# A change to a kernel

A Trainium2 kernel in raw Bass. Each change is traced through the code before it is run; then its result is given, and at the end why.

## The inputs

From the reference program:

~~~python
kernel_name = 'mk_conv_seq_d2_conv_nhwc64_0f0246'
~~~

The reference program's inputs, by name, type and shape:

~~~text
x: float32 [8, 256, 256, 64]
L0_conv_qkv_w: float32 [192, 64]
L0_conv_qkv_b: float32 [192]
L0_conv_proj_w: float32 [64, 64]
L0_conv_proj_b: float32 [64]
L0_conv_logit_scale: float32 [4, 1, 1]
L0_conv_cpb_w1: float32 [512, 2]
L0_conv_cpb_b1: float32 [512]
L0_conv_cpb_w2: float32 [4, 512]
L0_conv_norm1_g: float32 [64]
L0_conv_norm1_b: float32 [64]
L0_conv_norm2_g: float32 [64]
L0_conv_norm2_b: float32 [64]
L0_conv_fc1_w: float32 [256, 64]
L0_conv_fc1_b: float32 [256]
L0_conv_fc2_w: float32 [64, 256]
L0_conv_fc2_b: float32 [64]
L1_conv_w_real: float32 [64, 128, 128]
L1_conv_w_imag: float32 [64, 128, 128]
~~~

## The kernel

This version passes the check below. Parts that the changes do not touch are left out, as marked.

~~~python
from collections import namedtuple
from contextlib import ExitStack
import numpy as np
import concourse.bass as bass
from concourse import mybir
F32 = mybir.dt.float32
ALU = mybir.AluOpType
ACT = mybir.ActivationFunctionType
AX = mybir.AxisListType
P = 128
C = 64
HEADS, HD = 4, 16
WIN = 4
HID = 256
ROWS = 16
CPS = 8
# ... lines 17 to 23 stand in the diff
MODES = 128
T = 256
Group = namedtuple("Group", "s off")
def shape_constants():
    ax = np.arange(-(WIN - 1), WIN, dtype=np.float32)
    t = np.stack(np.meshgrid(ax, ax, indexing="ij"), axis=-1)
# ... lines 30 to 34 left out
    for p in range(P):
        qi, qj = (p % 32) // CPS, p % CPS
        for m in range(32):
            ki, kj = m // CPS, m % CPS
# ... lines 39 to 58 left out
def swin_then_fourier(nc, x, qkv_wt, qkv_b, v_b, proj_wt, proj_b, logit_scale, cpb_w1t, cpb_b1, cpb_w2t,
                      n1g, n1b, n2g, n2b, fc1_wt, fc1_b, fc2_wt, fc2_b, w_real, w_imag,
                      coords, pick, dft, inverse, average, out, y, mix):
    B, H, W, _ = x.shape
    NS = B * H // ROWS
    G = NS * GPS
    BL1, NCH = out.shape[0], C
    HALF = W // 2
    GC = HALF // GPS
    xr = x.rearrange("b h w c -> (b h) w c")
    yr = y.rearrange("b h c w -> (b h) c w")
    with ExitStack() as ctx:
# ... lines 71 to 74 left out
        ps = ctx.enter_context(nc.psum_tensor("ps", [P, 8, 512], F32))
        arena = sb("arena", 2 * T * C)
        used = [0]
        def carve(cols):
            a = used[0]
            used[0] += cols
            assert used[0] <= 2 * T * C
            return arena[:, a:a + cols]
        ident = carve(P)
        wqkv = carve(2 * 3 * C).rearrange("p (a n) -> p a n", a=2)
        wproj = carve(C)
        w1 = carve(2 * HID).rearrange("p (a n) -> p a n", a=2)
        b1 = carve(2)
        w2 = carve(2 * C).rearrange("p (k n) -> p k n", k=2)
        bqk = carve(2 * C)
# ... lines 90 to 96 stand in the diff
        cb1 = carve(4)
        cw2 = carve(4 * HEADS).rearrange("p (k h) -> p k h", k=4)
        hid = carve(4 * RELS).rearrange("p (k r) -> p k r", k=4)
        table = carve(HEADS)
# ... lines 101 to 107 stand in the diff
        qkn = carve(SLOTS * 2 * P).rearrange("p (s k h d) -> p s k h d", s=SLOTS, k=2, h=HEADS)
        qkT = carve(SLOTS * 2 * P).rearrange("p (s k n) -> p s k n", s=SLOTS, k=2)
        vpad = [sb(f"vpad{i}", SLOTS * P)[:, :].rearrange("p (s h d) -> p s h d", s=SLOTS, h=HEADS)
                for i in range(4)]
        prob = carve(HEADS * SLOTS * 32).rearrange("p (h s m) -> p h s m", h=HEADS, s=SLOTS)
        mx, sm, rs = (carve(HEADS * SLOTS) for _ in range(3))
        probT = carve(HEADS * SLOTS * 32).rearrange("p (h s n) -> p h s n", h=HEADS, s=SLOTS)
# ... lines 115 to 121 stand in the diff
        h2 = carve(SC)
        yo = carve(SC)
        ystripe = carve(ROWS * HALF).rearrange("p (r q n) -> p r q n", r=ROWS, q=GPS)
        NB = 4
        dftm, invm, avgm = sb("dftm", 1024), sb("invm", 512), sb("avgm", 512)
        wri = [sb(f"wri{i}", 2 * P) for i in range(2)]
# ... lines 128 to 130 left out
        orow = arena[:, :].rearrange("p (k n c) -> p k n c", k=2, c=C)
        att = ps[:, 0:4, :]
        S = att[:, :, 0:256].rearrange("p h (s m) -> p h s m", m=32)
        PV = att[:, :, 256:512].rearrange("p g (s n) -> p g s n", n=32)
        mmb = [ps[:, 4, :], ps[:, 5, :]]
        acc, tr = ps[:, 6, :], ps[:, 7, :]
        consts, made, set_up = sem("consts"), sem("made"), sem("set_up")
        made_id, pick_made = sem("made_id"), sem("pick_made")
        x_in = [sem("x_in0"), sem("x_in1")]
        xT_ps, xT_sb = sem("xT_ps"), sem("xT_sb")
        qkv_ps, qkv_sb = sem("qkv_ps"), sem("qkv_sb")
        squared, summed = sem("squared"), sem("summed")
        rooted, factor = sem("rooted"), sem("factor")
        qk_norm, v_put, xo_put = sem("qk_norm"), sem("v_put"), sem("xo_put")
        qkT_ps, qkT_sb = sem("qkT_ps"), sem("qkT_sb")
        S_ps, biased, maxed, shifted = sem("S_ps"), sem("biased"), sem("maxed"), sem("shifted")
        exped, prob_sum, probs, probT_sb = sem("exped"), sem("prob_sum"), sem("probs"), sem("probT_sb")
        pv_ps, oT_sb, proj_ps = sem("pv_ps"), sem("oT_sb"), sem("proj_ps")
        ln1_d, ln1_sq, ln1_ss, ln1_rt, ln1_n = (sem(f"ln1_{n}") for n in ("d", "sq", "ss", "rt", "n"))
        ln2_d, ln2_sq, ln2_ss, ln2_rt, ln2_n = (sem(f"ln2_{n}") for n in ("d", "sq", "ss", "rt", "n"))
        x1_sb, x1T_ps, x1T_sb = sem("x1_sb"), sem("x1T_ps"), sem("x1T_sb")
        fc1_ps, gelued, fc2_ps = sem("fc1_ps"), sem("gelued"), sem("fc2_ps")
        y_sb, yT_ps, yT_sb, y_out = sem("y_sb"), sem("yT_ps"), sem("yT_sb"), sem("y_out")
        w_in = [sem("w_in0"), sem("w_in1")]
        v_ps, v_sb, m_ps, m_sb = sem("v_ps"), sem("v_sb"), sem("m_ps"), sem("m_sb")
        m_out = [sem(f"m_out{i}") for i in range(NB)]
        ch_in = [sem(f"ch_in{i}") for i in range(NB)]
        o_ps, o_act, o_dve, rows_out = sem("o_ps"), sem("o_act"), sem("o_dve"), sem("rows_out")
        def there(g):
            return not isinstance(g.s, int) or 0 <= g.s * GPS + g.off < G
        def need(eng, s, per, g, n):
# ... lines 162 to 175 stand in the diff
        def slots(t):
            return t.rearrange("p (s c) -> p s c", s=SLOTS)
        def per_slot(t):
            return t.unsqueeze(2).to_broadcast([P, SLOTS, C])
        consts_in = 16 * 30
        block = ctx.enter_context(nc.Block())
        @block.sync
        def _(sp):
            n = [0]
            def const(dst, src):
                n[0] += 1
                sp.dma_start(dst, src).then_inc(consts, 16)
            sp.wait_ge(set_up, 7)
            for a in range(2):
                const(wqkv[a * C:a * C + C, a, :], qkv_wt)
                const(w1[a * C:a * C + C, a, :], fc1_wt)
            for h in range(HEADS):
                const(wproj[32 * h:32 * h + HD, :], proj_wt[h * HD:h * HD + HD, :])
            const(wproj[HD:HD + 1, :], proj_b)
# ... lines 195 to 197 left out
            const(bqk[:, 0:C], qkv_b[0, 0:C].partition_broadcast(P))
            for h in range(HEADS):
                const(bvcol[32 * h:32 * h + HD, :], v_b[h * HD:h * HD + HD, :])
            for dst, src in ((g1, n1g), (o1, n1b), (g2, n2g), (o2, n2b), (b2, fc2_b)):
                const(dst, src[0, :].partition_broadcast(P))
# ... lines 203 to 211 left out
            def mix_loads(c2, j, first):
                if not first:
                    sp.wait_ge(v_ps, c2 * 2 + (j - 1))
                sp.dma_start(wri[j][:, 0:P], w_real[bass.ds(c2 * 2 + j, 1)].rearrange("a m k -> (a m) k")).then_inc(w_in[j], 16)
                sp.dma_start(wri[j][:, P:2 * P], w_imag[bass.ds(c2 * 2 + j, 1)].rearrange("a m k -> (a m) k")).then_inc(w_in[j], 16)
            def mix_store(c2, j):
                sp.wait_ge(m_sb, c2 * 2 + j + 1)
                sp.dma_start(mix[bass.ds(c2 * 2 + j, 1)].rearrange("a p n -> (a p) n"), amat[j][:, :]).then_inc(m_out[j], 16)
            mix_loads(0, 0, True)
            mix_loads(0, 1, True)
            with sp.Fori(1, NCH // 2) as c2:
# ... lines 223 to 228 left out
            def load_x(g):
                par = g.off % 2
                q = g.off % GPS
                need(sp, xT_ps, 1, Group(g.s, g.off - 2), 1)
                need(sp, xo_put, 1, Group(g.s, g.off - 2), 1)
                src = xr[bass.ds(g.s * ROWS, ROWS)] if g.off < GPS else xr[bass.ds((g.s + 1) * ROWS, ROWS)]
                for sl in range(SLOTS):
                    c0 = (sl % 2) * HALF + q * GC + (sl // 2) * CPS
                    sp.dma_start(xin[par][:, sl, :], src[:, c0:c0 + CPS, :]).then_inc(x_in[par], 16)
            def store_y(s):
                need(sp, yT_sb, 1, Group(s, GPS - 1), 1)
                for a in range(2):
                    sp.dma_start(
                        yr[bass.ds(s * ROWS, ROWS), :, a * HALF:(a + 1) * HALF].rearrange("r c n -> c r n"),
                        ystripe[a * C:(a + 1) * C].rearrange("p r q n -> p r (q n)")).then_inc(y_out, 16)
            load_x(Group(0, 0))
            load_x(Group(0, 1))
            def step(s, k):
# ... lines 247 to 265 stand in the diff
            def channel_in(b, cq, j, before):
                if before is not None:
                    sp.wait_ge(o_ps, before)
                c = cq * NB + j
                sp.dma_start(amat[j][:, :], mix[bass.ds(c, 1)].rearrange("a p n -> (a p) n")).then_inc(ch_in[j], 16)
                sp.dma_start(xch[j][:, :].rearrange("p (k n) -> p k n", k=2),
                             y[b].rearrange("(k t) c n -> t k c n", k=2)[:, :, bass.ds(c, 1), :].rearrange("t k c n -> t k (c n)")).then_inc(ch_in[j], 16)
            for b in range(BL1):
                for j in range(NB):
                    channel_in(b, 0, j, b * NCH + j + 1 - NB if b else None)
                with sp.Fori(1, NCH // NB) as cq:
# ... lines 277 to 279 left out
        def _(pe):
            mm = pe.matmul
            pe.wait_ge(consts, consts_in)
            for k in range(4):
                mm(acc[:, k * RELS:(k + 1) * RELS], cw1[0:2, k * P:(k + 1) * P], cco[0:2, :],
                   start=True, stop=True).then_inc(made, 1)
            pe.wait_ge(set_up, 8)
            for k in range(4):
                ins = mm(tr[0:RELS, 0:HEADS], hid[:, k, :], cw2[:, k, :], start=(k == 0), stop=(k == 3))
            ins.then_inc(made, 1)
            pe.wait_ge(set_up, 10)
            for m in range(32):
                ins = mm(acc.rearrange("p (m h) -> p m h", h=HEADS)[:, m, :], picks[0:RELS + 1, m, :],
                         table[0:RELS + 1, :], start=True, stop=True)
            ins.then_inc(made, 1)
            pe.wait_ge(made_id, 12)
            mm(tr[:, 0:C], pickb, wproj, start=True, stop=True).then_inc(made, 1)
            def mix_step(c2, j, first):
# ... lines 298 to 300 left out
                mm(mmb[j], wri[j][:, 0:P], dftm[:, 0:512], start=True, stop=False)
                mm(mmb[j], wri[j][:, P:2 * P], dftm[:, 512:1024], start=False, stop=True).then_inc(v_ps, 1)
            def mix_step2(c2, j, first):
# ... lines 304 to 306 left out
                for k in range(2):
                    for r in range(2):
                        ins = mm(ps[:, j, k * T:(k + 1) * T], vri[j][:, r * T + k * P:r * T + (k + 1) * P],
                                 invm[:, r * T:(r + 1) * T], start=(r == 0), stop=(r == 1))
                ins.then_inc(m_ps, 1)
# ... lines 312 to 315 left out
            with pe.Fori(1, NCH // 2) as c2:
                for j in range(2):
                    mix_step(c2, j, False)
                for j in range(2):
                    mix_step2(c2, j, False)
            pe.wait_ge(m_sb, NCH)
# ... lines 322 to 339 stand in the diff
                                     qkT[32 * h:32 * h + HD, sl, 0, 32 * g:32 * g + 32],
                                     qkT[32 * h:32 * h + HD, sl, 1, 32 * g:32 * g + 32],
                                     start=True, stop=True, tile_position=(32 * h, 32 * g))
# ... lines 343 to 353 stand in the diff
                                     probT[32 * g:32 * g + 32, h, sl, :], start=True, stop=True,
# ... lines 355 to 446 stand in the diff
                if not first:
                    pe.wait_ge(o_dve if j % 2 else o_act, cq * 2 + (b * (NCH // 2) + j // 2 - 1))
                for k in range(2):
                    for r in range(2):
                        ins = mm(ps[:, j, k * T:(k + 1) * T], amat[j][:, r * T + k * P:r * T + (k + 1) * P],
                                 xch[j][:, r * T:(r + 1) * T], start=(r == 0), stop=(r == 1))
                ins.then_inc(o_ps, 1)
            for b in range(BL1):
                for j in range(NB):
                    channel(b, 0, j, b == 0)
                with pe.Fori(1, NCH // NB) as cq:
# ... lines 458 to 460 left out
        def _(act):
# ... lines 462 to 466 left out
            f(scale, scale, ACT.Exp).then_inc(set_up, 1)
            def mix_step(c2, j, first):
                act.wait_ge(v_ps, c2 * 2 + j + 1)
                if not first:
                    act.wait_ge(m_ps, c2 * 2 + (j - 1))
                f(vri[j][:, :], mmb[j], ACT.Copy).then_inc(v_sb, 1)
            for j in range(2):
                mix_step(0, j, True)
            with act.Fori(1, NCH // 2) as c2:
# ... lines 476 to 482 stand in the diff
                    need(act, ssd, 1, prev, 1)
                    f(nsq[kk], nd[kk], ACT.Square).then_inc(sqd, 1)
                def norm_root(g, kk, ssd, rtd, nn, prev):
# ... lines 486 to 534 stand in the diff
                f(orow[:, :, :, bass.ds(cq * NB + j, 1)].rearrange("p k n c -> p (k n) c"),
                  ps[:, j, :].unsqueeze(2), ACT.Copy).then_inc(o_act, 1)
            act.wait_ge(y_out, 32 * NS)
            for b in range(BL1):
                if b:
                    act.wait_ge(rows_out, 64 * b)
                with act.Fori(0, NCH // NB) as cq:
# ... lines 542 to 552 left out
        def _(dve):
            tt, ts = dve.tensor_tensor, dve.tensor_scalar
            dve.memset(wqkv, 0.0).then_inc(set_up, 1)
            dve.memset(wproj, 0.0).then_inc(set_up, 1)
            dve.memset(w1, 0.0).then_inc(set_up, 1)
            dve.memset(bqk, 0.0).then_inc(set_up, 1)
            dve.memset(bvcol, 0.0).then_inc(set_up, 1)
            dve.memset(table, OFF / 16).then_inc(set_up, 1)
            dve.memset(eps, 1e-5).then_inc(set_up, 1)
            dve.wait_ge(consts, consts_in)
            dve.wait_ge(made, 4)
            for k in range(4):
                ins = ts(hid[:, k, :], acc[:, k * RELS:(k + 1) * RELS], cb1[:, k:k + 1], 0.0, ALU.add, ALU.max)
            ins.then_inc(set_up, 1)
            dve.wait_ge(made, 5)
            dve.wait_ge(set_up, 8)
            dve.tensor_copy(table[0:RELS, :], tr[0:RELS, 0:HEADS]).then_inc(set_up, 1)
            dve.wait_ge(made, 6)
            ts(relb.rearrange("p h m -> p m h"), acc[:, 0:P].rearrange("p (m h) -> p m h", h=HEADS),
               16.0, None, ALU.mult).then_inc(set_up, 1)
# ... lines 573 to 576 left out
            dve.tensor_copy(wproj2, tr[:, 0:C]).then_inc(set_up, 1)
            def mix_step(c2, j, first):
                dve.wait_ge(m_ps, c2 * 2 + j + 1)
                if not first:
                    dve.wait_ge(m_out[j], c2 * 16)
                tt(amat[j][:, :], ps[:, j, :], avgm[:, :], ALU.add).then_inc(m_sb, 1)
            for j in range(2):
                mix_step(0, j, True)
            with dve.Fori(1, NCH // 2) as c2:
                for j in range(2):
# ... lines 587 to 633 stand in the diff
                    dve.tensor_reduce(ss, sq.rearrange("p (n d) -> p n d", d=HD), AX.X, ALU.add).then_inc(summed, 1)
# ... lines 635 to 650 stand in the diff
                    dve.reciprocal(rn, rt).then_inc(factor, 1)
# ... lines 652 to 674 stand in the diff
                dve.tensor_copy(orow[:, :, :, bass.ds(cq * NB + j, 1)].rearrange("p k n c -> p (k n) c"),
                                ps[:, j, :].unsqueeze(2)).then_inc(o_dve, 1)
            dve.wait_ge(y_out, 32 * NS)
            for b in range(BL1):
                if b:
                    dve.wait_ge(rows_out, 64 * b)
                with dve.Fori(0, NCH // NB) as cq:
# ... lines 682 to 684 left out
        def _(pool):
            tt = pool.tensor_tensor
            pool.memset(ident, 0.0).then_inc(made_id, 1)
            pool.wait_ge(made_id, 1)
            pool.affine_select(out=ident, in_=ident, compare_op=ALU.not_equal, fill=1.0, base=0,
                               pattern=[[-1, P]], channel_multiplier=1).then_inc(made_id, 1)
            pool.memset(qkn, 0.0).then_inc(made_id, 1)
            for v in vpad:
                pool.memset(v, 0.0).then_inc(made_id, 1)
            pool.wait_ge(made_id, 7)
            for v in vpad:
                pool.memset(v[:, :, :, HD:HD + 1], 1.0).then_inc(made_id, 1)
            pool.wait_ge(made_id, 11)
            pool.wait_ge(consts, consts_in)
            pool.tensor_copy(pickb, ident).then_inc(pick_made, 1)
# ... lines 700 to 738 stand in the diff
    t = lambda n: np.ascontiguousarray(np.asarray(inputs[L0 + n]).T)
    row = lambda n: np.asarray(inputs[L0 + n]).reshape(1, -1)
    cols = lambda n: np.ascontiguousarray(np.asarray(inputs[L0 + n]).reshape(-1, P).T)
    a = {"x": np.asarray(inputs["x"]), "qkv_wt": t("qkv_w"), "qkv_b": row("qkv_b"),
         "v_b": np.asarray(inputs[L0 + "qkv_b"])[2 * C:].reshape(-1, 1), "proj_wt": t("proj_w"),
         "proj_b": row("proj_b"), "logit_scale": np.asarray(inputs[L0 + "logit_scale"]).reshape(-1),
         "cpb_w1t": t("cpb_w1"), "cpb_b1": cols("cpb_b1"), "cpb_w2t": t("cpb_w2"),
         "n1g": row("norm1_g"), "n1b": row("norm1_b"), "n2g": row("norm2_g"), "n2b": row("norm2_b"),
         "fc1_wt": t("fc1_w"), "fc1_b": cols("fc1_b"), "fc2_wt": t("fc2_w"), "fc2_b": row("fc2_b"),
# ... lines 748 to 750 left out
def kernel(**inputs):
# ... lines 752 to 762 left out
    args.append(nc.dram_tensor("mix", (C, P, 2 * T), F32, kind="Internal").ap())
# ... lines 764 to 766 left out
~~~

## The check

Each version is built for the chip and then run in the instruction-level simulator with its race detector on. The run must end, and the outputs must be finite and agree with the reference within bounds. A version can fail by a data race, a semaphore race, a deadlock, NaN or inf, wrong values, a read of memory that it has not written, or a refusal by the build. The simulator fills memory that was never written with NaN and refuses most reads of bytes that still belong to an earlier tile.

## Change 1, to the kernel above

~~~diff
--- before.py
+++ after.py
@@ -17,7 +17,8 @@
 SLOTS = 8
 PAIRS = SLOTS // 2
 GPS = 4
-LAG = 4
+LAG = 5
+PEEL = 2
 OFF = -30000.0
 RELS = (2 * WIN - 1) ** 2
 KERNEL = 25
@@ -90,7 +91,7 @@
         bvcol, pickb, wproj2 = carve(1), carve(P), carve(C)
         g1, o1, g2, o2, b2 = (carve(C) for _ in range(5))
         scale = carve(HEADS)
-        eps, warm = carve(1), carve(1)
+        eps, warm = carve(1), carve(3)
         relb = carve(HEADS * 32).rearrange("p (h m) -> p h m", h=HEADS)
         picks = carve(32 * P).rearrange("p (m q) -> p m q", m=32)
         cw1, cco = carve(512), carve(RELS)
@@ -101,7 +102,7 @@
         SC = SLOTS * C
         xin = [carve(SC).rearrange("p (s c) -> p s c", s=SLOTS) for _ in range(2)]
         xo1 = [carve(SC) for _ in range(4)]
-        xT = [carve(PAIRS * P).rearrange("p (s n) -> p s n", s=PAIRS) for _ in range(2)]
+        xT = carve(PAIRS * P).rearrange("p (s n) -> p s n", s=PAIRS)
         qk = carve(SLOTS * 2 * C).rearrange("p (s n) -> p s n", s=SLOTS)
         sq = carve(SLOTS * 2 * C)
         ss, rt, rn = (carve(SLOTS * 2 * HEADS) for _ in range(3))
@@ -115,7 +116,7 @@
         oT = carve(SLOTS * P).rearrange("p (s g n) -> p s g n", s=SLOTS, g=4)
         nd, nsq = [carve(SC) for _ in range(2)], [carve(SC) for _ in range(2)]
         lsum, lssq, lrt, lrs = ([carve(SLOTS) for _ in range(2)] for _ in range(4))
-        x1 = [carve(SC) for _ in range(2)]
+        x1 = carve(SC)
         x1o2 = [carve(SC) for _ in range(2)]
         x1T = carve(PAIRS * P)
         hT = carve(2 * 2 * 512).rearrange("p (a k n) -> p a k n", a=2, k=2)
@@ -162,14 +163,13 @@
             if there(g):
                 eng.wait_ge(s, g.s * (GPS * per) + (g.off * per + n))
         def over_groups(eng, step):
-            for k in range(GPS):
-                step(0, k)
-            if NS > 1:
-                with eng.Fori(1, NS) as s:
-                    for k in range(GPS):
-                        step(s, k)
-            for k in range(LAG):
-                step(NS, k)
+            for i in range(PEEL * GPS):
+                step(i // GPS, i % GPS)
+            with eng.Fori(PEEL, NS) as s:
+                for k in range(GPS):
+                    step(s, k)
+            for i in range(LAG):
+                step(NS + i // GPS, i % GPS)
         last = Group(NS - 1, GPS - 1)
         def row(t):
             return t.unsqueeze(1).to_broadcast([P, SLOTS, C])
@@ -247,19 +247,15 @@
                 if k < 2 or not isinstance(s, int) or s < NS - 1:
                     if there(Group(s, k + 2)):
                         load_x(Group(s, k + 2))
-                if k == GPS - 1 and not (isinstance(s, int) and s == 0):
-                    store_y(s - 1)
-            for k in range(GPS):
-                step(0, k)
-            if NS > 2:
-                with sp.Fori(1, NS - 1) as s:
-                    for k in range(GPS):
-                        step(s, k)
-            if NS > 1:
+                if k == 0 and not (isinstance(s, int) and s < 2):
+                    store_y(s - 2)
+            for i in range(PEEL * GPS):
+                step(i // GPS, i % GPS)
+            with sp.Fori(PEEL, NS - 1) as s:
                 for k in range(GPS):
-                    step(NS - 1, k)
-            for k in range(LAG):
-                step(NS, k)
+                    step(s, k)
+            for i in range(GPS + LAG):
+                step(NS - 1 + i // GPS, i % GPS)
             sp.wait_ge(y_out, 32 * NS)
             for j in range(2):
                 sp.wait_ge(m_out[j], 16 * (NCH // 2))
@@ -322,18 +318,13 @@
             pe.wait_ge(set_up, 14)
             pe.wait_ge(made_id, 11)
             def step(s, k):
-                i0, i1, i2, i3, i4, i5 = (Group(s, k - d) for d in range(6))
+                i0, i1, i2, i3, i4, i5, i6 = (Group(s, k - d) for d in range(7))
                 par = k % 2
                 def turn(dst, tiles, done):
                     for j, t in enumerate(tiles):
                         ins = pe.transpose(dst[:, j * P:(j + 1) * P], t, ident)
                     ins.then_inc(done, 1)
                 def scores(sl):
-                    pe.wait_ge(made_id, 11)
-                    if sl == 0:
-                        need(pe, oT_sb, 1, i3, 1)
-                    if sl % 2 == 0:
-                        need(pe, qkT_sb, 4, i1, sl // 2 + 1)
                     for h in range(HEADS):
                         for g in range(4):
                             ins = mm(S[32 * g:32 * g + 32, h, sl, :],
@@ -343,11 +334,6 @@
                     if sl == SLOTS - 1:
                         ins.then_inc(S_ps, 1)
                 def weighted(sl):
-                    if sl == 0:
-                        pe.wait_ge(made_id, 11)
-                        need(pe, probT_sb, 1, i2, 1)
-                        need(pe, v_put, 4, i2, 4)
-                        need(pe, biased, 1, i1, 1)
                     for g in range(4):
                         for h in range(HEADS):
                             ins = mm(PV[32 * h:32 * h + 32, g, sl, :], vpad[(k - 2) % 4][32 * g:32 * g + 32, sl, h, :],
@@ -355,92 +341,129 @@
                                      tile_position=(32 * g, 32 * h))
                     if sl == SLOTS - 1:
                         ins.then_inc(pv_ps, 1)
-                def qk_turned(f):
-                    if f == 0:
-                        need(pe, qk_norm, 1, i0, 1)
-                    if f < 2:
-                        need(pe, gelued, 4, i3, 3 + f)
+                def second_layer(p):
+                    if p == 0:
+                        need(pe, gelued, 4, i4, 4)
+                        need(pe, ln1_d, 2, i3, 2)
                         if not there(i3):
-                            need(pe, v_put, 4, i0, 3 + f)
-                    else:
-                        need(pe, qkT_sb, 4, i0, f - 1)
-                    turn(mmb[f % 2], [qkn[:, 2 * f + j // 2, j % 2, :, :].rearrange("p h d -> p (h d)")
-                                      for j in range(4)], qkT_ps)
-                for sl in range(SLOTS):
-                    if there(i1):
-                        scores(sl)
-                    if sl == 3 and there(i0):
-                        pe.wait_ge(x_in[par], s * (2 * SLOTS * 16) + (k // 2 + 1) * SLOTS * 16)
-                        need(pe, yT_sb, 1, i5, 1)
-                        if not there(i5):
-                            need(pe, x1T_sb, 1, i4, 1)
-                            need(pe, xT_sb, 1, i1, 1)
-                        turn(tr, [xin[par][:, 2 * p:2 * p + 2, :].rearrange("p s c -> p (s c)")
-                                  for p in range(PAIRS)], xT_ps)
-                if there(i4):
-                    need(pe, gelued, 4, i4, 4)
-                    need(pe, ln1_d, 2, i3, 2)
-                    if not there(i3):
-                        need(pe, ln2_d, 3, i5, 1)
-                    for sl in range(SLOTS):
+                            need(pe, ln2_d, 3, i5, 1)
+                    for sl in (2 * p, 2 * p + 1):
                         for kk in range(2):
                             ins = mm(acc[:, sl * C:(sl + 1) * C],
                                      hT[:, sl % 2, kk, (sl // 2) * P:(sl // 2 + 1) * P], w2[:, kk, :],
                                      start=(kk == 0), stop=(kk == 1))
-                    ins.then_inc(fc2_ps, 1)
-                if there(i0):
-                    need(pe, xT_sb, 1, i0, 1)
-                    for p in range(PAIRS):
-                        if p < 2:
-                            need(pe, qkT_sb, 4, i1, 3 + p)
-                        else:
-                            need(pe, v_put, 4, i0, p - 1)
-                        mm(mmb[p % 2][:, 0:6 * C], xT[par][:, p, :], wqkv.rearrange("p a n -> p (a n)"),
-                           start=True, stop=True).then_inc(qkv_ps, 1)
-                for sl in range(SLOTS):
-                    if there(i2):
-                        weighted(sl)
-                    if sl == 1 and there(i3):
+                    if p == PAIRS - 1:
+                        ins.then_inc(fc2_ps, 1)
+                def qk_turned(f):
+                    if f == 0:
+                        need(pe, qk_norm, 1, i1, 1)
+                    if f < 2:
+                        need(pe, gelued, 4, i4, 3 + f)
+                        if not there(i4):
+                            need(pe, v_put, 4, i1, 3 + f)
+                    else:
+                        need(pe, qkT_sb, 4, i1, f - 1)
+                    turn(mmb[f % 2], [qkn[:, 2 * f + j // 2, j % 2, :, :].rearrange("p h d -> p (h d)")
+                                      for j in range(4)], qkT_ps)
+                def project(p):
+                    if p == 0:
+                        need(pe, oT_sb, 1, i3, 1)
+                        need(pe, ln2_d, 3, i5, 1)
+                        if not there(i5):
+                            need(pe, ln1_d, 2, i4, 2)
+                    for sl in (2 * p, 2 * p + 1):
+                        ins = mm(acc[:, sl * C:(sl + 1) * C], oT[:, sl, :, :].rearrange("p g n -> p (g n)"),
+                                 wproj2, start=True, stop=True)
+                    if p == PAIRS - 1:
+                        ins.then_inc(proj_ps, 1)
+                def qkv(p):
+                    if p == 0:
+                        need(pe, xT_sb, 1, i0, 1)
+                    if p < 2:
+                        need(pe, qkT_sb, 4, i1, 3 + p)
+                    else:
+                        need(pe, v_put, 4, i0, p - 1)
+                    mm(mmb[p % 2][:, 0:6 * C], xT[:, p, :], wqkv.rearrange("p a n -> p (a n)"),
+                       start=True, stop=True).then_inc(qkv_ps, 1)
+                def first_layer(j):
+                    if j == 0:
+                        need(pe, x1T_sb, 1, i3, 1)
+                    if j < 2:
+                        need(pe, v_put, 4, i0, 3 + j)
+                        if not there(i0):
+                            need(pe, qkT_sb, 4, i1, 3 + j)
+                            need(pe, gelued, 4, i4, 3 + j)
+                    else:
+                        need(pe, gelued, 4, i3, j - 1)
+                    mm(mmb[j % 2], w1[:, j // 2, (j % 2) * P:(j % 2 + 1) * P], x1T,
+                       start=True, stop=True).then_inc(fc1_ps, 1)
+                if there(i0):
+                    pe.wait_ge(x_in[par], s * (2 * SLOTS * 16) + (k // 2 + 1) * SLOTS * 16)
+                    need(pe, yT_sb, 1, i6, 1)
+                    if not there(i6):
+                        need(pe, x1T_sb, 1, i4, 1)
+                        need(pe, xT_sb, 1, i1, 1)
+                    turn(tr, [xin[par][:, 2 * p:2 * p + 2, :].rearrange("p s c -> p (s c)")
+                              for p in range(PAIRS)], xT_ps)
+                if there(i1):
+                    qk_turned(0)
+                    qk_turned(1)
+                if there(i3):
+                    project(0)
+                    project(1)
+                if there(i1):
+                    qk_turned(2)
+                if there(i3):
+                    project(2)
+                if there(i1):
+                    qk_turned(3)
+                if there(i3):
+                    project(3)
+                if there(i0):
+                    qkv(0)
+                if there(i1):
+                    need(pe, qkT_sb, 4, i1, 4)
+                    need(pe, oT_sb, 1, i3, 1)
+                if there(i0):
+                    qkv(1)
+                if there(i1):
+                    scores(0)
+                    scores(1)
+                if there(i0):
+                    qkv(2)
+                    qkv(3)
+                for p in range(PAIRS):
+                    if p == PAIRS - 1 and there(i3):
                         need(pe, x1_sb, 3, i3, 2)
                         need(pe, xT_sb, 1, i0, 1)
                         if not there(i0):
-                            need(pe, yT_sb, 1, i5, 1)
-                            need(pe, xT_sb, 1, last, 1)
-                        turn(tr, [x1[(k - 3) % 2][:, p * P:(p + 1) * P] for p in range(PAIRS)], x1T_ps)
-                if there(i3):
-                    need(pe, x1T_sb, 1, i3, 1)
-                    for j in range(4):
-                        if j < 2:
-                            need(pe, v_put, 4, i0, 3 + j)
-                            if not there(i0):
-                                need(pe, qkT_sb, 4, last, 3 + j)
-                                need(pe, gelued, 4, i4, 3 + j)
-                        else:
-                            need(pe, gelued, 4, i3, j - 1)
-                        mm(mmb[j % 2], w1[:, j // 2, (j % 2) * P:(j % 2 + 1) * P], x1T,
-                           start=True, stop=True).then_inc(fc1_ps, 1)
-                if there(i4):
-                    need(pe, y_sb, 2, i4, 2)
-                    need(pe, x1T_sb, 1, i3, 1)
-                    if not there(i3):
-                        need(pe, yT_sb, 1, i5, 1)
-                    turn(tr, [yo[:, p * P:(p + 1) * P] for p in range(PAIRS)], yT_ps)
-                for sl in range(SLOTS):
+                            need(pe, yT_sb, 1, i6, 1)
+                        turn(tr, [x1[:, q * P:(q + 1) * P] for q in range(PAIRS)], x1T_ps)
+                    if there(i4):
+                        second_layer(p)
+                    if p < PAIRS - 1 and there(i1):
+                        scores(2 * p + 2)
+                        scores(2 * p + 3)
+                if there(i3):
+                    first_layer(0)
+                if there(i2):
+                    need(pe, biased, 1, i1, 1)
+                    need(pe, probT_sb, 1, i2, 1)
+                    need(pe, v_put, 4, i2, 4)
+                if there(i3):
+                    first_layer(1)
+                for p in range(PAIRS):
                     if there(i2):
-                        if sl == 0:
-                            need(pe, oT_sb, 1, i2, 1)
-                            need(pe, ln2_d, 3, i4, 1)
-                            if not there(i4):
-                                need(pe, ln1_d, 2, i3, 2)
-                        ins = mm(acc[:, sl * C:(sl + 1) * C], oT[:, sl, :, :].rearrange("p g n -> p (g n)"),
-                                 wproj2, start=True, stop=True)
-                        if sl == SLOTS - 1:
-                            ins.then_inc(proj_ps, 1)
-                    if there(i0):
-                        if sl in (3, 4):
-                            qk_turned(sl - 3)
-                        if sl in (6, 7):
-                            qk_turned(sl - 4)
+                        weighted(2 * p)
+                        weighted(2 * p + 1)
+                    if p in (1, 2) and there(i3):
+                        first_layer(p + 1)
+                    if p == 2 and there(i5):
+                        need(pe, y_sb, 2, i5, 2)
+                        need(pe, x1T_sb, 1, i3, 1)
+                        if not there(i3):
+                            need(pe, yT_sb, 1, i6, 1)
+                        turn(tr, [yo[:, q * P:(q + 1) * P] for q in range(PAIRS)], yT_ps)
             over_groups(pe, step)
             def channel(b, cq, j, first):
                 pe.wait_ge(ch_in[j], cq * 32 + (b * (NCH // NB) + 1) * 32)
@@ -476,7 +499,7 @@
                 for j in range(2):
                     mix_step(c2, j, False)
             def step(s, k):
-                i0, i1, i2, i3, i4, i5 = (Group(s, k - d) for d in range(6))
+                i0, i1, i2, i3, i4, i5, i6 = (Group(s, k - d) for d in range(7))
                 par = k % 2
                 def norm_square(g, kk, d, sqd, ssd, last, prev):
                     need(act, d, last, g, last)
@@ -486,49 +509,52 @@
                     need(act, ssd, 1, g, 1)
                     need(act, nn, 2, prev, 2)
                     f(lrt[kk], lssq[kk], ACT.Sqrt, scale=1.0 / C, bias=eps).then_inc(rtd, 1)
-                def qk_out(j):
-                    need(act, qkT_ps, 4, i0, j + 1)
-                    if j == 0:
-                        need(act, S_ps, 1, i1, 1)
-                    f(qkT[:, 2 * j:2 * j + 2, :, :].rearrange("p s k n -> p (s k n)"), mmb[j % 2],
-                      ACT.Copy).then_inc(qkT_sb, 1)
+                def load_table(i, func):
+                    f(warm[:, i:i + 1], eps, func)
+                if there(i3):
+                    need(act, pv_ps, 1, i3, 1)
+                    need(act, proj_ps, 1, i4, 1)
+                    f(oT.rearrange("p s g n -> p g s n"), PV, ACT.Copy).then_inc(oT_sb, 1)
                 if there(i0):
                     need(act, xT_ps, 1, i0, 1)
-                    f(xT[par].rearrange("p s n -> p (s n)"), tr, ACT.Copy).then_inc(xT_sb, 1)
-                if there(i1):
-                    need(act, shifted, 1, i1, 1)
+                    f(xT.rearrange("p s n -> p (s n)"), tr, ACT.Copy).then_inc(xT_sb, 1)
+                if there(i1):
+                    for j in range(4):
+                        need(act, qkT_ps, 4, i1, j + 1)
+                        if j == 0:
+                            need(act, S_ps, 1, i2, 1)
+                        f(qkT[:, 2 * j:2 * j + 2, :, :].rearrange("p s k n -> p (s k n)"), mmb[j % 2],
+                          ACT.Copy).then_inc(qkT_sb, 1)
+                if there(i2):
+                    need(act, shifted, 1, i2, 1)
                     pr = prob.rearrange("p h s m -> p (h s m)")
                     f(pr, pr, ACT.Exp).then_inc(exped, 1)
+                if there(i3):
+                    norm_square(i3, 0, ln1_d, ln1_sq, ln1_ss, 2, i4)
+                load_table(1, ACT.Sqrt)
                 if there(i0):
                     need(act, qkv_sb, 4, i0, 4)
                     need(act, summed, 2, i1, 1)
                     f(sq, qk.rearrange("p s n -> p (s n)"), ACT.Square).then_inc(squared, 1)
-                if there(i4):
-                    norm_square(i4, 1, ln2_d, ln2_sq, ln2_ss, 3, i5)
+                if there(i5):
+                    norm_root(i5, 1, ln2_ss, ln2_rt, ln2_n, i6)
+                if there(i3):
+                    norm_root(i3, 0, ln1_ss, ln1_rt, ln1_n, i4)
                 if there(i0):
                     need(act, summed, 2, i0, 2)
                     need(act, factor, 2, i1, 1)
                     f(rt, ss, ACT.Sqrt).then_inc(rooted, 1)
-                if there(i4):
-                    norm_root(i4, 1, ln2_ss, ln2_rt, ln2_n, i5)
-                if there(i3):
-                    f(warm, eps, ACT.Gelu)
-                if there(i2):
-                    need(act, pv_ps, 1, i2, 1)
-                    need(act, proj_ps, 1, i3, 1)
-                    f(oT.rearrange("p s g n -> p g s n"), PV, ACT.Copy).then_inc(oT_sb, 1)
-                if there(i3):
+                if there(i3):
+                    load_table(2, ACT.Gelu)
                     for j in range(4):
                         need(act, fc1_ps, 4, i3, j + 1)
                         if j == 0:
                             need(act, fc2_ps, 1, i4, 1)
                         f(hT[:, j // 2, j % 2, :], mmb[j % 2], ACT.Gelu, bias=b1[:, j % 2:j % 2 + 1]).then_inc(gelued, 1)
-                if there(i0):
-                    for j in range(4):
-                        qk_out(j)
-                if there(i2):
-                    norm_square(i2, 0, ln1_d, ln1_sq, ln1_ss, 2, i3)
-                    norm_root(i2, 0, ln1_ss, ln1_rt, ln1_n, i3)
+                if there(i1):
+                    load_table(0, ACT.Exp)
+                if there(i4):
+                    norm_square(i4, 1, ln2_d, ln2_sq, ln2_ss, 3, i5)
             over_groups(act, step)
             def put(b, cq, j):
                 act.wait_ge(o_ps, cq * NB + (b * NCH + j + 1))
@@ -587,47 +613,46 @@
                     mix_step(c2, j, False)
             pr3 = prob.rearrange("p h s m -> p (h s) m")
             def step(s, k):
-                i0, i1, i2, i3, i4, i5 = (Group(s, k - d) for d in range(6))
-                def norm_sums(src, g, kk, d, n0, last):
+                i0, i1, i2, i3, i4, i5, i6 = (Group(s, k - d) for d in range(7))
+                def norm_sum(src, kk, d):
                     dve.tensor_reduce(lsum[kk], slots(src), AX.X, ALU.add).then_inc(d, 1)
-                    need(dve, d, last, g, n0 + 1)
+                def norm_nd(src, g, kk, d, per):
+                    need(dve, d, per, g, per - 1)
                     dve.scalar_tensor_tensor(slots(nd[kk]), per_slot(lsum[kk]), 1.0 / C, slots(src),
                                              ALU.mult, ALU.subtract).then_inc(d, 1)
-                def norm_scale(g, kk, sqd, ssd, rtd, nn):
+                def norm_var(g, kk, sqd, ssd):
                     need(dve, sqd, 1, g, 1)
                     dve.tensor_reduce(lssq[kk], slots(nsq[kk]), AX.X, ALU.add).then_inc(ssd, 1)
+                def norm_scale(g, kk, rtd, nn):
                     need(dve, rtd, 1, g, 1)
                     dve.reciprocal(lrs[kk], lrt[kk]).then_inc(nn, 1)
                     need(dve, nn, 2, g, 1)
                     tt(slots(nd[kk]), slots(nd[kk]), per_slot(lrs[kk]), ALU.mult).then_inc(nn, 1)
-                if there(i1):
-                    need(dve, S_ps, 1, i1, 1)
-                    need(dve, probT_sb, 1, i2, 1)
-                    tt(prob, S, relb.unsqueeze(2).to_broadcast([P, HEADS, SLOTS, 32]), ALU.add).then_inc(biased, 1)
-                if there(i1):
-                    need(dve, biased, 1, i1, 1)
-                    need(dve, shifted, 1, i2, 1)
-                    dve.tensor_reduce(mx, pr3, AX.X, ALU.max).then_inc(maxed, 1)
-                if there(i4):
-                    need(dve, fc2_ps, 1, i4, 1)
-                    tt(slots(h2), slots(acc), row(b2), ALU.add).then_inc(ln2_d, 1)
-                if there(i0):
-                    for p in range(PAIRS):
-                        need(dve, qkv_ps, 4, i0, p + 1)
-                        if p == 0:
-                            need(dve, qk_norm, 1, i1, 1)
-                            need(dve, squared, 1, i1, 1)
-                            need(dve, pv_ps, 1, i4, 1)
-                        tt(qk[:, 2 * p:2 * p + 2, :],
-                           mmb[p % 2][:, 0:6 * C].rearrange("p (s n) -> p s n", s=2)[:, :, 0:2 * C],
-                           bqk.unsqueeze(1).to_broadcast([P, 2, 2 * C]), ALU.add).then_inc(qkv_sb, 1)
-                        dve.tensor_copy(vpad[k][:, 2 * p:2 * p + 2, :, 0:HD],
-                                        mmb[p % 2][:, 0:6 * C].rearrange("p (s n) -> p s n", s=2)[:, :, 2 * C:3 * C]
-                                        .rearrange("p s (h d) -> p s h d", h=HEADS)).then_inc(v_put, 1)
-                if there(i4):
-                    need(dve, ln2_d, 3, i4, 1)
-                    need(dve, y_sb, 2, i5, 2)
-                    norm_sums(h2, i4, 1, ln2_d, 1, 3)
+                def qkv_out(p):
+                    need(dve, qkv_ps, 4, i0, p + 1)
+                    if p == 0:
+                        need(dve, qk_norm, 1, i1, 1)
+                        need(dve, squared, 1, i1, 1)
+                        need(dve, pv_ps, 1, i4, 1)
+                    tt(qk[:, 2 * p:2 * p + 2, :],
+                       mmb[p % 2][:, 0:6 * C].rearrange("p (s n) -> p s n", s=2)[:, :, 0:2 * C],
+                       bqk.unsqueeze(1).to_broadcast([P, 2, 2 * C]), ALU.add).then_inc(qkv_sb, 1)
+                    dve.tensor_copy(vpad[k][:, 2 * p:2 * p + 2, :, 0:HD],
+                                    mmb[p % 2][:, 0:6 * C].rearrange("p (s n) -> p s n", s=2)[:, :, 2 * C:3 * C]
+                                    .rearrange("p s (h d) -> p s h d", h=HEADS)).then_inc(v_put, 1)
+                if there(i3):
+                    need(dve, proj_ps, 1, i3, 1)
+                    norm_sum(acc, 0, ln1_d)
+                if there(i0):
+                    qkv_out(0)
+                if there(i3):
+                    need(dve, x1_sb, 3, i4, 2)
+                    norm_nd(acc, i3, 0, ln1_d, 2)
+                if there(i0):
+                    for p in (1, 2, 3):
+                        qkv_out(p)
+                if there(i3):
+                    norm_var(i3, 0, ln1_sq, ln1_ss)
                 if there(i0):
                     need(dve, squared, 1, i0, 1)
                     need(dve, rooted, 1, i1, 1)
@@ -635,16 +660,13 @@
                     need(dve, summed, 2, i0, 1)
                     ts(ss, ss, 1e-24, None, ALU.max).then_inc(summed, 1)
                 if there(i3):
-                    need(dve, x1T_ps, 1, i3, 1)
-                    dve.tensor_copy(x1T, tr).then_inc(x1T_sb, 1)
-                if there(i1):
-                    need(dve, exped, 1, i1, 1)
+                    norm_scale(i3, 0, ln1_rt, ln1_n)
+                if there(i2):
+                    need(dve, exped, 1, i2, 1)
                     dve.tensor_reduce(sm, pr3, AX.X, ALU.add).then_inc(prob_sum, 1)
-                    need(dve, prob_sum, 2, i1, 1)
-                    need(dve, probs, 1, i2, 1)
+                    need(dve, prob_sum, 2, i2, 1)
+                    need(dve, probs, 1, i3, 1)
                     dve.reciprocal(rs, sm).then_inc(prob_sum, 1)
-                if there(i4):
-                    norm_scale(i4, 1, ln2_sq, ln2_ss, ln2_rt, ln2_n)
                 if there(i0):
                     need(dve, rooted, 1, i0, 1)
                     need(dve, qk_norm, 1, i1, 1)
@@ -652,23 +674,40 @@
                     need(dve, factor, 2, i0, 1)
                     rq = rn.rearrange("p (s k h) -> p s k h", s=SLOTS, k=2)[:, :, 0, :]
                     tt(rq, rq, scale.unsqueeze(1).to_broadcast([P, SLOTS, HEADS]), ALU.mult).then_inc(factor, 1)
-                if there(i1):
-                    need(dve, probs, 1, i1, 1)
-                    need(dve, pv_ps, 1, i2, 1)
+                if there(i5):
+                    norm_scale(i5, 1, ln2_rt, ln2_n)
+                if there(i3):
+                    need(dve, x1T_ps, 1, i3, 1)
+                    dve.tensor_copy(x1T, tr).then_inc(x1T_sb, 1)
+                if there(i2):
+                    need(dve, probs, 1, i2, 1)
+                    need(dve, pv_ps, 1, i3, 1)
                     dve.transpose(probT.rearrange("p h s n -> p (h s n)"),
                                   prob.rearrange("p h s m -> p (h s m)")).then_inc(probT_sb, 1)
+                if there(i1):
+                    need(dve, S_ps, 1, i1, 1)
+                    need(dve, probT_sb, 1, i2, 1)
+                    tt(prob, S, relb.unsqueeze(2).to_broadcast([P, HEADS, SLOTS, 32]), ALU.add).then_inc(biased, 1)
                 if there(i4):
-                    need(dve, yT_ps, 1, i4, 1)
-                    if k == 0 and not (isinstance(s, int) and s < 2):
+                    need(dve, fc2_ps, 1, i4, 1)
+                    tt(slots(h2), slots(acc), row(b2), ALU.add).then_inc(ln2_d, 1)
+                if there(i1):
+                    need(dve, biased, 1, i1, 1)
+                    need(dve, shifted, 1, i2, 1)
+                    dve.tensor_reduce(mx, pr3, AX.X, ALU.max).then_inc(maxed, 1)
+                if there(i4):
+                    need(dve, ln2_d, 3, i4, 1)
+                    norm_sum(h2, 1, ln2_d)
+                    need(dve, y_sb, 2, i5, 2)
+                    norm_nd(h2, i4, 1, ln2_d, 3)
+                if there(i5):
+                    need(dve, yT_ps, 1, i5, 1)
+                    if k == 1 and not (isinstance(s, int) and s < 2):
                         dve.wait_ge(y_out, s * 32 - 32)
-                    dve.tensor_copy(ystripe[:, :, k, :].rearrange("p r (i j) -> p i r j", j=CPS),
+                    dve.tensor_copy(ystripe[:, :, (k - LAG) % GPS, :].rearrange("p r (i j) -> p i r j", j=CPS),
                                     tr.rearrange("p (i r j) -> p i r j", i=PAIRS, j=CPS)).then_inc(yT_sb, 1)
-                if there(i2):
-                    need(dve, proj_ps, 1, i2, 1)
-                    need(dve, x1_sb, 3, i3, 2)
-                    norm_sums(acc, i2, 0, ln1_d, 0, 2)
-                if there(i2):
-                    norm_scale(i2, 0, ln1_sq, ln1_ss, ln1_rt, ln1_n)
+                if there(i4):
+                    norm_var(i4, 1, ln2_sq, ln2_ss)
             over_groups(dve, step)
             def put(b, cq, j):
                 dve.wait_ge(o_ps, cq * NB + (b * NCH + j + 1))
@@ -700,39 +739,40 @@
             pool.wait_ge(pick_made, 1)
             tt(pickb[:, HD:HD + 1], pickb[:, HD:HD + 1], bvcol, ALU.add).then_inc(made_id, 1)
             def step(s, k):
-                i0, i1, i2, i3, i4, i5 = (Group(s, k - d) for d in range(6))
+                i0, i1, i2, i3, i4, i5, i6 = (Group(s, k - d) for d in range(7))
                 par = k % 2
                 hs = HEADS * SLOTS
                 pr3 = prob.rearrange("p h s m -> p (h s) m")
-                if there(i1):
-                    need(pool, maxed, 1, i1, 1)
-                    tt(pr3, pr3, mx.unsqueeze(2).to_broadcast([P, hs, 32]), ALU.subtract).then_inc(shifted, 1)
-                if there(i0):
-                    pool.wait_ge(x_in[par], s * (2 * SLOTS * 16) + (k // 2 + 1) * SLOTS * 16)
-                    tt(slots(xo1[k]), xin[par], row(o1), ALU.add).then_inc(xo_put, 1)
-                if there(i1):
-                    need(pool, prob_sum, 2, i1, 2)
+                if there(i3):
+                    need(pool, ln1_n, 2, i3, 2)
+                    need(pool, x1T_ps, 1, i4, 1)
+                    tt(slots(nd[0]), slots(nd[0]), row(g1), ALU.mult).then_inc(x1_sb, 1)
+                    need(pool, x1_sb, 3, i3, 1)
+                    tt(x1, xo1[(k - 3) % 4], nd[0], ALU.subtract).then_inc(x1_sb, 1)
+                if there(i2):
+                    need(pool, prob_sum, 2, i2, 2)
                     tt(pr3, pr3, rs.unsqueeze(2).to_broadcast([P, hs, 32]), ALU.mult).then_inc(probs, 1)
-                if there(i4):
-                    need(pool, ln2_n, 2, i4, 2)
-                    need(pool, yT_ps, 1, Group(s, k - 5), 1)
-                    tt(slots(nd[1]), slots(nd[1]), row(g2), ALU.mult).then_inc(y_sb, 1)
-                    need(pool, y_sb, 2, i4, 1)
-                    tt(yo, x1o2[k % 2], nd[1], ALU.subtract).then_inc(y_sb, 1)
                 if there(i0):
                     need(pool, factor, 2, i0, 2)
                     need(pool, qkT_ps, 4, i1, 4)
                     tt(qkn.rearrange("p s k h d -> p (s k h) d")[:, :, 0:HD],
                        qk.rearrange("p s (n d) -> p (s n) d", d=HD),
                        rn.unsqueeze(2).to_broadcast([P, SLOTS * 2 * HEADS, HD]), ALU.mult).then_inc(qk_norm, 1)
-                if there(i2):
-                    need(pool, ln1_n, 2, i2, 2)
-                    need(pool, x1T_ps, 1, i4, 1)
-                    tt(slots(nd[0]), slots(nd[0]), row(g1), ALU.mult).then_inc(x1_sb, 1)
-                    need(pool, x1_sb, 3, i2, 1)
-                    tt(x1[k % 2], xo1[(k - 2) % 4], nd[0], ALU.subtract).then_inc(x1_sb, 1)
-                    need(pool, x1_sb, 3, i2, 2)
-                    tt(slots(x1o2[k % 2]), slots(x1[k % 2]), row(o2), ALU.add).then_inc(x1_sb, 1)
+                if there(i5):
+                    need(pool, ln2_n, 2, i5, 2)
+                    need(pool, yT_ps, 1, i6, 1)
+                    tt(slots(nd[1]), slots(nd[1]), row(g2), ALU.mult).then_inc(y_sb, 1)
+                    need(pool, y_sb, 2, i5, 1)
+                    tt(yo, x1o2[(k - 5) % 2], nd[1], ALU.subtract).then_inc(y_sb, 1)
+                if there(i1):
+                    need(pool, maxed, 1, i1, 1)
+                    tt(pr3, pr3, mx.unsqueeze(2).to_broadcast([P, hs, 32]), ALU.subtract).then_inc(shifted, 1)
+                if there(i3):
+                    need(pool, x1_sb, 3, i3, 2)
+                    tt(slots(x1o2[(k - 3) % 2]), slots(x1), row(o2), ALU.add).then_inc(x1_sb, 1)
+                if there(i0):
+                    pool.wait_ge(x_in[par], s * (2 * SLOTS * 16) + (k // 2 + 1) * SLOTS * 16)
+                    tt(slots(xo1[k]), xin[par], row(o1), ALU.add).then_inc(xo_put, 1)
             over_groups(pool, step)
 def arrays_of(inputs):
     L0, L1 = "L0_conv_", "L1_conv_"
~~~

### Trace

1. The hunks, in order.
- Constants: `LAG` 4 to 5, new `PEEL = 2`.
- Carves: `warm` 1 to 3 columns, `xT` two buffers to one, `x1` two to one.
- `over_groups` peels 8 steps, loops from 2, and drains 5.
- SP: `store_y(s - 2)` at k == 0, with the same peeling.
- PE: `scores` and `weighted` lose their inner waits. `second_layer`, `qk_turned`, `project`, `qkv` and `first_layer` are interleaved anew. Banks 0-3 hold S/PV, 4-5 `mmb`, 6 `acc`, 7 `tr`.
- ACT, DVE and Pool: stages are reordered and shifted (softmax on i2, LN1 on i3, LN2 ending on i5).

2. Space. `xT` gives back 512 columns and `x1` 512, while `warm` takes 2. The arena total falls, so this closes.

3. Loop tails. With LAG 5 the drain steps are (NS,0..3) and (NS+1,0). The last group is 4NS-1, and its i5 step is 4NS+4 = (NS+1,0), so it is covered. SP runs `GPS + LAG` = 9 steps from NS-1 and ends on (NS+1,0), which stores stripe NS-1. DVE writes group 4(s-1) to `ystripe` at (s,1) after `y_out >= 32s-32`, that is, s-1 stores of two DMAs each, stripes 0..s-2. At s = 2 this is 32, stripe 0. Column `(k - LAG) % GPS` at k = 1 is 0. The counts agree.

4. Single `xT`. ACT writes `xT` after `xT_ps` of i0. PE issues those transposes after the previous step's four `qkv` matmuls. The Trainium skill's tensor engine page states that MATMULs start and complete in program order, so `xT_ps` implies that the reads of `xT` are done. Closed.

5. Single `x1`. Pool writes `x1` for i3 after `x1T_ps` of i4, which covers PE's read. Pool's own earlier reader, the `x1o2` add, works on the same partitions and precedes it on Pool, and each core serves its own partitions in turn. PE waits `x1_sb` 2 of i3 before reading. `x1o2[(k - 5) % 2]` is read for i5 before `x1o2[(k - 3) % 2]`, the same slot, is written for i3 later in the Pool step. Closed.

6. `tr`. For i0, PE waits `yT_sb` of i6, the last user in the previous step. For x1T it waits `xT_sb` i0, and for yT `x1T_sb` i3. In the early steps `xT_sb` i1 and `x1T_sb` i4 stand in. Closed.

7. `acc`. `project(0)` of i3 follows the previous step's `second_layer` on i5 through `ln2_d` 1 of i5. `second_layer(0)` waits `ln1_d` 2 of i3, after DVE's second read of `acc`. Step 3, where i5 is absent, has no earlier reader in the group loop. Closed.

8. Is there a cycle in a full step? PE's transposes of qkn need `qk_norm` i1, made in Pool's previous step. ACT's oT, xT and qkT copies then run. DVE's `qkv_out` feeds ACT's Square; `ln1_d` comes after `qkv_out(0)`. ACT's `norm_root` of i3 comes after that Square and before `rooted`. DVE's `summed` precedes `norm_scale(i3)`. Pool makes x1, and PE turns it at p == 3 with all scores already issued. DVE copies x1T, transposes prob, and does `biased` and `ln2_d`. Pool's y work needs only `ln2_n` i5. The final yT copy comes after the `ln2_d` that ACT's last `norm_square` needs, and after GELU's inputs are available. No cycle appears.

9. S banks. Writers are `scores` of i1 on PE; the reader is DVE `tt(prob, S, relb...)` with `then_inc(biased, 1)`, also on i1. In a middle step g, PE runs `need(pe, biased, 1, i1, 1)` before `weighted`, so group g-1's S has been read before step g+1 scores group g. That wait stands under `if there(i2):`. What happens at step 1?

10. At step 1, i1 is group 0 and i2 is group -1, so the block is skipped. PE writes S for group 0 and goes to step 2 without waiting for `biased` of group 0. At step 2, `scores(0)` writes `S[..., h, 0, :]` for group 1. Its `biased` wait stands after all scores and names group 1. The question is whether another wait carries the order.

11. PE waits in step 2 before `scores(0)`:
- `x_in[0]` for group 2. SP loads it after `xT_ps` and `xo_put` of group 0. No edge from `biased`.
- `xT_sb` of group 1 and later of group 2. ACT's xT copies depend on PE transposes, and ACT's step 1 depends on `qkv_sb`, `summed` and `factor`; its `shifted` wait is for i2 and is absent.
- `qk_norm` of group 1. Pool makes it in step 1 after `factor` 2 of group 1 and `qkT_ps` of group 0, before the `shifted` block of group 0.
- `v_put` 3 and 4 of group 1. DVE makes these in step 1 before `biased` of group 0.
- `qkT_sb` 1..4 of group 1. ACT needs `qkT_ps` and `S_ps` of group 0. `S_ps` says S was written, not read.
- `oT_sb` of i3, absent.

12. DVE order in step 1 is `qkv_out`, `summed`, `factor` 1 and 2 for group 1, and only then the S read of group 0. All DVE increments that reach PE come before that read. The first later one, `v_put` 1 of group 2, is met by `qkv(2)`, which stands after `scores(0)` and `scores(1)`.

13. Did the old order cover it? DVE formerly read S at the head of step 1, before that step's `v_put` and `factor`; PE's `qk_turned` in the same step waited on `qk_norm` of group 1, so the read was carried. The move of `biased` behind `factor` removes that path at the first pair of groups.

14. The access is the same bytes: DVE reads all of S in banks 0-3 while PE may write slots 0 and 1 of every head on all quadrants. The Trainium skill's PSUM page also counts a TensorE write against a VectorE read on one bank and quadrant as a collision. Usual timings may place the read first, because Pool, PE and ACT work lies between; no semaphore states it.

15. Later steps: from step 2 the `biased` wait runs each time. At the drain, PV writes wait for `biased` if group i1 exists; otherwise that read was waited on earlier. `prob` and `probT` reuse are held by `probT_sb` i2 and `pv_ps` i3. No further fault appears.

16. The buffers, counts and steady state hold. The one gap is PE's `scores(0)` and `scores(1)` of group 1 against DVE's read of S for group 0, unordered on every run by the printed waits. The forecast is a data race on PSUM in step 2.

Verdict before the run: it fails with a data race (chance of passing: 14 in 100).

### Result

The version failed with a data race.

~~~text
PsumBankConflict: PSUM bank conflict (core 0): PE WRITE(ps) and the earlier DVE READ(ps) both use PSUM bank 0, partitions 0-31, and nothing orders them: the earlier instruction is DVE instruction #104 and engine PE is only synchronized with DVE instructions through #103.
Prior Instruction I-7110 : DVE TensorTensor wait:S[S_ps]>=1 out=[dt.float32@arena_set+16792:[[32768, 128], [1, 1024]]] in=[dt.float32@ps_set:[[4096, 128], [512, 4], [1, 256]], dt.float32@arena_set+1867:[[32768, 128], [32, 4], [0, 8], [1, 32]]] op=AluOpType.add  update:S[biased]++1
Current Instruction I-1475 :  PE Matmult out=[dt.float32@ps_set:[[4096, 32], [1, 32]]] in=[dt.float32@arena_set+14872:[[32768, 16], [1, 32]], dt.float32@arena_set+14744:[[32768, 16], [1, 32]]] start_tensor_calc=True stop_tensor_calc=True tile_size=(32, 32) tile_position=(0, 0) 
~~~

## Trying a fix

Steps 9 to 13 found this: PE Matmult I-1475, `scores` at slot 0 of group 1, is unordered after DVE #104 (I-7110), the bank 0 read for group 0; PE knows DVE through #103. Step 1 skips the `biased` wait under `there(i2)`; it has to run whenever group i1 exists.

~~~diff
--- before.py
+++ after.py
@@ -447,6 +447,7 @@
                 if there(i3):
                     first_layer(0)
+                if there(i1):
+                    need(pe, biased, 1, i1, 1)
                 if there(i2):
-                    need(pe, biased, 1, i1, 1)
                     need(pe, probT_sb, 1, i2, 1)
                     need(pe, v_put, 4, i2, 4)
~~~

Step 1 now waits for `biased` of group 0 before step 2 issues `scores(0)`. Everywhere else the waits stay the same. DVE can reach that read, since PE has already issued step 1's `qkv` and scores, so no cycle appears. `biased` for group 1 needs a later `S_ps`, so the count is safe. The remaining risk is a second fault hidden behind this early one, perhaps in the drain or in a left-out line. Chance of passing: 84 in 100.

The patched version failed with a data race.

~~~text
RaceCondition: Single-core race (core 0)
WRITE(arena) without proper synchronization with prior op READ(arena) which is Pool instruction #47, but this WRITE is only synchronized with Pool instructions through #46.
Prior Instruction I-8293 :  PL TensorTensor wait:S[y_sb]>=1 out=[dt.float32@arena_set+26680:[[32768, 128], [1, 512]]] in=[dt.float32@arena_set+22584:[[32768, 128], [1, 512]], dt.float32@arena_set+20472:[[32768, 128], [1, 512]]] op=AluOpType.subtract  update:S[y_sb]++1
Current Instruction I-8297 :  PL TensorTensor wait:S[x1_sb]>=8 out=[dt.float32@arena_set+22584:[[32768, 128], [1, 512]]] in=[dt.float32@arena_set+22072:[[32768, 128], [1, 512]], dt.float32@arena_set+1731:[[32768, 128], [0, 8], [1, 64]]] op=AluOpType.add  update:S[x1_sb]++1
~~~

### A second try, on top of the first

The first fault is gone, and another that it hid now shows. Pool I-8297 writes arena column 22584 while Pool #47 (I-8293), which reads it, is known only through #46. I-8297 waits `x1_sb` >= 8 = 3*2 + 2: the `x1o2[(k - 3) % 2]` add of group 2 at step 5. I-8293 is the `yo` subtract of group 0 in that step, reading `x1o2[(k - 5) % 2]`, the same slot. The change moved the readers to i5 and the writers to i3, after them in program order, which step 5 took as enough; the checker asks for completion. The write must wait for `y_sb` 2 of i5. The single `x1` needs nothing: its write waits `x1_sb` 3*i3 + 1, which includes the previous group's third increment.

~~~diff
--- before.py
+++ after.py
@@ -771,4 +771,5 @@
                 if there(i3):
                     need(pool, x1_sb, 3, i3, 2)
+                    need(pool, y_sb, 2, i5, 2)
                     tt(slots(x1o2[(k - 3) % 2]), slots(x1), row(o2), ALU.add).then_inc(x1_sb, 1)
                 if there(i0):
~~~

The subtract is the second `y_sb` increment of group i5, so the wait puts the overwrite after that read. Pool issued the subtract earlier in the same step, so no cycle arises, and `need` skips an absent i5. `h2`, `lsum` and `lssq` are rewritten after waits that already include their last readers. Steps past 5, the rolled loop and the drain have not been shown clean, so a later unordered reuse is the main risk. Chance of passing: 82 in 100.

The patched version passed the check.

The run confirms that both faults are gone in the simulator; the patched version was not run on a chip. The patch cures them and keeps the change's pipeline. The first hunk ran alone: the PSUM message went and the `x1o2` one came. The `y_sb` hunk ran together with it. PE gives up running from step 1 into step 2 before group 0's S is read, and Pool gives up overlapping the two `x1o2` operations. The second hunk answers the check's rule: both operations give the same partitions to the same Q7 core, and a core starts its share of an instruction only after it has finished its share of the one before, so no overwrite of unread bytes on a chip is shown there. No further place to mend shows in the printed code.

## Why change 1 failed

The PSUM page of the Trainium skill decides the first fault: a TensorE write and a VectorE read of one bank and quadrant must be kept apart by a semaphore. ACT's wait on `S_ps` proves S written, not read. Before the change, DVE read S at the head of the step, ahead of the `factor` work behind `qk_norm`, so PE's wait on `qk_norm` carried the read. Left unordered, an overlap on a chip raises `PSUM_COLLISION` and spoils the read; whether timing brings one was not run.

The rule of the second fault is that the race detector wants the completion of a read before its bytes are rewritten, on the same engine too. Before the change, that completion reached Pool through other engines. PE waited for `y_sb` 2 of i4 before it turned `yo`, DVE waited for `yT_ps`, and only then came `ln1_n` of i2, on which Pool waited before it overwrote the slot. Now Pool waits for `ln1_n` of i3 before it runs the `yo` subtract, so that wait says nothing of the subtract.

The trace in hindsight. The forecast of a data race was right. Steps 9 to 12 decided it and hold: the skipped wait at step 1, the `scores(0)` write at step 2, and the list of waits showing that no edge follows DVE's S read. Step 13 correctly names the protection that was lost. Step 5, though, closes `x1o2` on Pool's program order alone, and the first try's run refuted that closure for the simulator. With it fall the statement of step 15 that no further fault appears and, in step 16, both the "one gap" and the claim that the buffers and the steady state hold, since every step from 5 on with both groups runs the same pair of operations. Step 8 says that Pool's y work needs only `ln2_n` of i5; the code also waits for `yT_ps` of i6, which PE gives in the previous step, so its finding of no cycle stands. Step 5 is right on the single `x1` in its result, but the order that the check needs there comes from the `x1_sb` wait before the write. Recounted: 9 SP tail steps, `y_out` 32 at s = 2, 512 columns each for `xT` and `x1`. Step 14's remark on usual timings is a guess that the results do not test. The patched version bears out steps 3 and 8 in the simulator: the stripe counts hold and no deadlock appears.

To carry over. When a PSUM read is moved later within a software-pipelined step, recheck the first groups by hand: a read-done wait guarded by an older group's existence is skipped there, and an indirect path through earlier increments of the reading engine may no longer include the read. Recheck buffer reuse within one engine too: program order alone may not satisfy the check, and a reordering can cut the path through other engines that proved the read complete.
